# A change to a kernel

A Trainium2 kernel in raw Bass. Each change is traced through the code before it is run; then its result is given, and at the end why.

## The inputs

From the reference program:

~~~python
kernel_name = 'mk_adaln_d1_jaxref_r8_e7e124'
~~~

The reference program's inputs, by name, type and shape:

~~~text
L0_attn_hidden_states: float32 [8, 256, 128]
L0_attn_ln1_g: float32 [128]
L0_attn_ln1_b: float32 [128]
L0_attn_wq: float32 [128, 128]
L0_attn_bq: float32 [128]
L0_attn_wk: float32 [128, 128]
L0_attn_bk: float32 [128]
L0_attn_wv: float32 [128, 128]
L0_attn_bv: float32 [128]
L0_attn_wproj: float32 [128, 128]
L0_attn_bproj: float32 [128]
L0_attn_ln2_g: float32 [128]
L0_attn_ln2_b: float32 [128]
L0_attn_w1: float32 [128, 512]
L0_attn_b1: float32 [512]
L0_attn_w2: float32 [512, 128]
L0_attn_b2: float32 [128]
L0_ffn_Wg: float32 [8, 128, 128]
L0_ffn_Wu: float32 [8, 128, 128]
L0_ffn_Wd: float32 [8, 128, 128]
L0_ffn_Wr: float32 [128, 8]
L0_ffn_temperature: float32 [1]
L0_c: float32 [8, 128]
L0_wmod: float32 [128, 768]
~~~

## The kernel

This version passes the check below. Parts that the changes do not touch are left out, as marked.

~~~python
from contextlib import ExitStack
import concourse.bass as bass
from concourse import mybir
from concourse.alu_op_type import AluOpType as ALU
F32 = mybir.dt.float32
BF16 = mybir.dt.bfloat16
F32R = mybir.dt.float32r
ACT = mybir.ActivationFunctionType
AX_X = mybir.AxisListType.X
P = 128
B, S, D = 8, 256, 128
TPB = S // P
NT = B * TPB
NH, HD = 16, 8
H2 = NH // 2
WIN = 64
PAD = WIN // 4
LINE = S + 2 * PAD
TERMS = 6
DEEP = 3
ROWS = HD * TERMS
MROWS = ROWS + 2
VC = 2 * HD
FF = 4
E = 8
GT = 4
NG = NT // GT
GW = GT * P
LAG = 6
PIECES = 4
EPS = 1e-5
SCALE = float(HD) ** -0.5
CA, SA, GA, GB = range(4)
LN1G, LN1B, BQ, BK, BV, LN2G, LN2B, B1 = range(8)
ZONE_MID = 0.36787944117144233
ZONE_LOW = 0.21231792754821915
ZONE_HIGH = 0.5
EARLY = 5
def build(nc, x, wqkvp, w1, w2, wg, wu, wd, wr, temp, c_t, wmod, cols, rows, ident, alpha, vmask,
          earlier, out):
    ctx = ExitStack()
    def sb(name, shape, dt=F32):
        return ctx.enter_context(nc.sbuf_tensor(name, shape, dt))
    def sem(name):
        return ctx.enter_context(nc.semaphore(name))
    ahead_by = {}
    def counts_from(s, n):
        ahead_by[s.name] = n
        return s
    def after(s, n):
        return (max(n, 0) if isinstance(n, int) else n) + ahead_by.get(s.name, 0)
    def apart(eng):
        eng.sem_inc(waits_met, 1)
    def ds(i, n):
        return slice(i, i + n) if isinstance(i, int) else bass.ds(i, n)
    with ctx:
        wa = sb("wa", [P, 4, D])
        w1s = sb("w1s", [P, FF, P])
# ... lines 59 to 67 left out
        col = sb("col", [P, 7 + FF])
# ... lines 69 to 78 left out
        scb = sb("scb", [P, B, P])
# ... lines 80 to 97 left out
        prob = sb("prob", [P, 2, H2, 2, WIN])
        pvs = sb("pvs", [P, 4, P])
        rsum = sb("rsum", [P, NH, 2])
        fac = sb("fac", [P, NH, 2])
        ctxn = sb("ctxn", [P, 2, 2, D])
        ctxt = sb("ctxt", [P, S])
        xh2 = [sb(f"xh2{i}", [P, GT, D]) for i in range(2)]
        h2t = sb("h2t", [P, NT * P])
        resb = sb("resb", [P, GT, D])
        comb = sb("comb", [P, GT, D])
        rt = [sb(f"rt{i}", [P, NT, E]) for i in range(5)]
        rc = [sb(f"rc{i}", [P, NT, E, E]) for i in range(2)]
        gsign = sb("gsign", [P, B, D])
        rsm = [sb(f"rsm{i}", [P, NT]) for i in range(3)]
        sg = [sb(f"sg{i}", [P, GW]) for i in range(2)]
        acc = sb("acc", [P, GT, D])
        fin = sb("fin", [P, GT, D])
        with ExitStack() as attention:
            vb = [attention.enter_context(nc.sbuf_tensor(f"vb{i}", [P, 2, NH, 2, 2, VC], F32)) for i in range(2)]
            qst = [[attention.enter_context(nc.sbuf_tensor(f"qst{i}{eo}", [P, H2, LINE], BF16)) for eo in range(2)]
                   for i in range(DEEP)]
            kst = [attention.enter_context(nc.sbuf_tensor(f"kst{i}", [P, H2, LINE], BF16)) for i in range(DEEP)]
            parts_of = [attention.enter_context(nc.sbuf_tensor(f"parts{i}", [P, 3, 2, LINE], BF16)) for i in range(2)]
        gt = sb("gt", [P, FF, GW])
        wpart = sb("wpart", [P, 2, E, P], F32R)
        wrest = sb("wrest", [P, 2, E, P], F32R)
        h3part = sb("h3part", [P, NT * P], F32R)
        h3rest = sb("h3rest", [P, NT * P], F32R)
        h3t = sb("h3t", [P, NT * P])
        hh = [sb(f"hh{i}", [P, GW]) for i in range(E)]
        psa, psb = [ctx.enter_context(nc.psum_tensor(f"pair{i}", [P, 2, 512], F32)) for i in range(2)]
        bk = [pair[:, i, :] for pair in (psa, psb) for i in range(2)]
        bk += [ctx.enter_context(nc.psum_tensor(f"bank{i}", [P, 512], F32)) for i in range(4, 8)]
        (psv, pst), (w0b, w1b) = bk[4:6], bk[6:8]
        scr = nc.dram_tensor("stack_scratch", [B, 2, TERMS, P, LINE], BF16, kind="Internal").ap()
        waits_met = sem("waits_met")
        x_first, x_second, x_rest = sem("x_first"), sem("x_second"), sem("x_rest")
        c_loaded, wms_loaded = sem("c_loaded"), sem("wms_loaded")
        small_loaded, wa_loaded = sem("small_loaded"), sem("wa_loaded")
        late_loaded, moe_loaded = sem("late_loaded"), sem("moe_loaded")
# ... lines 138 to 144 left out
        mod_ready = sem("mod_ready")
# ... lines 146 to 156 left out
        v_done, v_ready = sem("v_done"), sem("v_ready")
        a_done, max_done = sem("a_done"), sem("max_done")
        mp_step = sem("mp_step")
        mt_done, mt_ready = sem("mt_done"), sem("mt_ready")
        mrow_ready = [sem(f"mrow_ready{i}") for i in range(2)]
        b_done, exp_done = sem("b_done"), sem("exp_done")
        pv_done = sem("pv_done")
        pvs_ready, pt_done = sem("pvs_ready"), sem("pt_done")
        norm_step = sem("norm_step")
        ctx_done, ctxt_ready = sem("ctx_done"), sem("ctxt_ready")
        proj_done, att_ready = sem("proj_done"), sem("att_ready")
        ln2_step, ln2_root = sem("ln2_step"), sem("ln2_root")
        gate_a_step, gate_b_step = sem("gate_a_step"), sem("gate_b_step")
        xh2_ready = sem("xh2_ready")
        t2_done, h2t_ready = sem("t2_done"), sem("h2t_ready")
        w1_done, gelu_done = sem("w1_done"), sem("gelu_done")
        w2_done = sem("w2_done")
        resb_ready = sem("resb_ready")
        comb_step = sem("comb_step")
        ln3_step, ln3_root = sem("ln3_step"), sem("ln3_root")
        t3_done, h3t_ready = sem("t3_done"), sem("h3t_ready")
        h3rest_ready = sem("h3rest_ready")
        wpart_ready, wrest_ready = sem("wpart_ready"), sem("wrest_ready")
        router_done = sem("router_done")
        rt_step, rt_exp = sem("rt_step"), sem("rt_exp")
        gate_done, up_done = sem("gate_done"), sem("up_done")
        silu_done, hh_ready = sem("silu_done"), sem("hh_ready")
        down_done = sem("down_done")
# ... lines 185 to 188 left out
                 h2t_ready, t2_done]
        for s in ahead:
            counts_from(s, 1)
        counts_from(out_stored, 16)
        def finish(eng, g):
            eng.wait_ge(acc_step, after(acc_step, GT * E * (g + 1)))
            eng.wait_ge(out_stored, after(out_stored, 16 * g))
            gb = modb[:, ds(2 * g, 2), GB:GB + 1, :].broadcast_to([P, 2, TPB, D])
            eng.tensor_tensor(fin[:].rearrange("p (b k) d -> p b k d", b=2),
                              acc[:].rearrange("p (b k) d -> p b k d", b=2), gb, ALU.mult).then_inc(fin_step, 1)
            eng.wait_ge(fin_step, after(fin_step, 2 * g + 1))
            eng.tensor_tensor(fin[:], fin[:], xs[:, ds(GT * g, GT), :], ALU.add).then_inc(fin_step, 1)
        def gate(eng, c, sign, step):
            eng.wait_ge(mod_ready, after(mod_ready, 2 * B))
            g_v = modb[:, :, c, :]
            eng.tensor_scalar(sign, g_v, 0.0, 0.5, ALU.is_ge, ALU.subtract).then_inc(step, 1)
            eng.wait_ge(step, after(step, 1))
            eng.tensor_tensor(g_v, g_v, sign, ALU.mult).then_inc(step, 1)
            eng.wait_ge(step, after(step, 2))
            eng.tensor_scalar(g_v, g_v, 0.125, 4.0, ALU.max, ALU.mult).then_inc(step, 1)
            eng.wait_ge(step, after(step, 3))
            eng.tensor_tensor(g_v, g_v, sign, ALU.mult).then_inc(step, 1)
            eng.wait_ge(step, after(step, 4))
        block = ctx.enter_context(nc.Block())
        def group_normed(b):
            return b - (B - NG + 1) if b >= B - NG + 1 else None
        @block.sync
        def _(sp):
            def write_terms(b, k):
                parts = parts_of[b % 2]
                queries = ((0, 3, parts[:, 0:1, 0, :].broadcast_to([P, 3, LINE])),
                           (3, 2, parts[:, 1:2, 0, :].broadcast_to([P, 2, LINE])),
                           (5, 1, parts[:, 2:3, 0, :]))
                keys = ((0, 3, parts[:, :, 1, :]), (3, 2, parts[:, 0:2, 1, :]), (5, 1, parts[:, 0:1, 1, :]))
                dst = scr[b, k].rearrange("t p n -> p t n")
                for t0, n, src in (queries, keys)[k]:
                    sp.dma_start(dst[:, t0:t0 + n, :], src).then_inc((q_written, k_written)[k][b % 2], 16)
            def write_parts(b):
                sp.wait_ge(parts_step, after(parts_step, 3 * (b + 1)))
                write_terms(b, 0)
                write_terms(b, 1)
            def read_stack(b, k, stack, written, ready):
                sp.wait_ge(written[b % 2], after(written[b % 2], 48 * (b // 2 + 1)))
                rows_of = scr[b, k].rearrange("t (d h) n -> (t d) h n", h=NH)
                for r in range(2):
                    sp.dma_start(stack[64 * r:64 * r + ROWS], rows_of[:, H2 * r:H2 * r + H2, :]).then_inc(ready, 16)
            def read_stacks(b):
                n = b % DEEP
                if b >= DEEP:
                    sp.wait_ge(b_done, after(b_done, 8 * (b - DEEP + 1)))
                read_stack(b, 0, qst[n][0], q_written, stack_ready[n])
                read_stack(b, 1, kst[n], k_written, stack_ready[n])
            def write_mrow(b, hf):
                sp.wait_ge(mt_ready, after(mt_ready, 2 * b + hf + 1))
                for par in range(2):
                    r, at = 64 * par + ROWS, 16 * par
                    sp.dma_start(qst[b % DEEP][hf][r:r + 2, :, 32 * hf:32 * hf + S],
                                 mt[hf][at:at + 16, :]
                                 ).then_inc(mrow_ready[hf], 16)
# ... lines 248 to 256 left out
            sp.dma_start(wa[:], wqkvp.rearrange("p (c d) -> p c d", c=4)).then_inc(wa_loaded, 16)
            sp.dma_start(xs[:, 2 * TPB:NT], x_v[:, 2 * TPB:NT]).then_inc(x_rest, 16)
            sp.wait_ge(warm_ready, after(warm_ready, 1))
            for n in range(DEEP):
# ... lines 261 to 277 left out
            def load_late():
                for dst, src in ((w1s, w1.rearrange("p (c d) -> p c d", c=FF)),
                                 (w2s, w2.rearrange("p (c d) -> p c d", c=FF))):
                    sp.dma_start(dst[:], src).then_inc(late_loaded, 16)
            def load_moe():
                for dst, src in ((wgs, wg.rearrange("p (e i) -> p e i", e=E)),
                                 (wus, wu.rearrange("p (e i) -> p e i", e=E)),
                                 (wds, wd.rearrange("p (e d) -> p e d", e=E)), (wrs, wr),
                                 (temps, temp.rearrange("(o n) -> o n", o=1).broadcast_to([P, 1])),
                                 (earl, earlier.rearrange("o e f -> o e f").broadcast_to([P, E, E]))):
                    sp.dma_start(dst[:], src).then_inc(moe_loaded, 16)
            def step(b):
                if b + 2 < B:
                    read_stacks(b + 2)
                if b + 1 < B:
                    write_mrow(b + 1, 0)
                if b + 3 < B:
                    write_parts(b + 3)
                if b + 1 < B:
                    write_mrow(b + 1, 1)
                if b == B - 3:
                    load_late()
                elif b == B - 2:
                    load_moe()
# ... lines 302 to 310 left out
        def _(pe):
            def keep_busy(n):
                for _ in range(n):
                    pe.matmul(psv[:, S:2 * S], ones[:, 0:P], ones[:], start=True, stop=True)
            def modulation(b, bank):
                pe.wait_ge(scb_ready, after(scb_ready, 1 if b < 2 else 2))
                pe.matmul(bank[:], scb[:, b, :], wms[:, 0:4, :], start=True, stop=True).then_inc(mod_done, 1)
            def transpose_x(b):
                pe.wait_ge(ln_dve, after(ln_dve, 14 * (b + 1)))
                for k in range(TPB):
                    m = pe.transpose(w0b[:, k * P:(k + 1) * P], x1h[:, k, :], idf[:])
                m.then_inc(xt_done, 1)
            def project_qk(b):
                n = b % 2
                pe.wait_ge(x1t_ready, after(x1t_ready, 2 * (b + 1)))
                pe.matmul(w0b[:, 0:LINE], wa[:, 0, :], x1t[n][:], start=True, stop=True)
                pe.matmul(w1b[:, 0:LINE], wa[:, 1, :], x1t[n][:], start=True, stop=True
                          ).then_inc(qk_done, 1)
            def project_v(b, eo):
                n = b % 2
                pe.wait_ge(x1v_ready, after(x1v_ready, b + 1))
                for sel in range(2):
                    j, at = 2 * eo + sel, 32 * eo + P * sel
                    m = pe.matmul(w0b[:, j * P:(j + 1) * P], x1v[n][:, at:at + P], wa[:, 2, :],
                                  start=True, stop=True)
                m.then_inc(v_done, 1)
            def spans(eo, sel):
                return [(half, 32 * (4 * sel + 2 * half + eo)) for half in range(2)]
# ... lines 339 to 368 left out
            def transpose_m(b, hf):
                pe.wait_ge(mp_step, after(mp_step, 4 * b + 2 * hf + 2))
                pe.wait_ge(norm_step, after(norm_step, 3 * (2 * b + hf - 2)))
                for sel in range(2):
                    m = pe.transpose(pst[0:32, 64 * sel:64 * sel + 64].bitcast(BF16),
                                     mp[:, sel].rearrange("p a c h -> p (a c h)"), idb[:])
                m.then_inc(mt_done, 1)
# ... lines 376 to 390 left out
            def turn_sums(b, eo):
                pe.wait_ge(pvs_ready, after(pvs_ready, 2 * b + eo + 1))
                pe.wait_ge(norm_step, after(norm_step, 3 * (2 * b + eo)))
                pe.wait_ge(mt_ready, after(mt_ready, min(2 * b + eo + 3, 2 * B)))
                for k in range(4):
                    m = pe.transpose(pst[:, k * P:(k + 1) * P], pvs[:, k, :], idf[:])
                m.then_inc(pt_done, 1)
            def gather_context(b):
                pe.wait_ge(norm_step, after(norm_step, 6 * (b + 1)))
                for eo in range(2):
                    for half in range(2):
                        at = 32 * eo + WIN * half
                        dst = w1b[:, at:at + 2 * P].rearrange("p (s q) -> p s q", s=2)[:, :, 0:WIN]
                        m = pe.matmul(dst, ctxn[:, eo, half, :], idf[:], start=(eo == half == 0), stop=True,
                                      skip_group_check=True)
                m.then_inc(ctx_done, 1)
            def project_out(b):
                pe.wait_ge(ctxt_ready, after(ctxt_ready, b + 1))
                for k in range(TPB):
                    m = pe.matmul(w1b[:, k * P:(k + 1) * P], ctxt[:, k * P:(k + 1) * P], wa[:, 3, :],
                                  start=True, stop=True)
                m.then_inc(proj_done, 1)
            def turn_tokens(g):
                pe.wait_ge(xh2_ready, after(xh2_ready, g + 1))
                if g < 2:
                    pe.wait_ge(max_done, after(max_done, 4 * B))
                else:
                    pe.wait_ge(h2t_ready, after(h2t_ready, g - 1))
                for k in range(GT):
                    m = pe.transpose(bk[g % 2][:, k * P:(k + 1) * P], xh2[g % 2][:, k, :], idf[:])
                m.then_inc(t2_done, 1)
            def first(g, c):
                pe.wait_ge(h2t_ready, after(h2t_ready, g + 1))
                if g:
                    pe.wait_ge(gelu_done, after(gelu_done, FF * (g - 1) + c + 1))
                elif c < 2:
                    pe.wait_ge(exp_done, after(exp_done, 4 * B))
                elif c == 2:
                    pe.wait_ge(norm_step, after(norm_step, 6 * B))
                pe.matmul(bk[2 + c][:], w1s[:, c, :], h2t[:, GW * g:GW * (g + 1)], start=True, stop=True
                          ).then_inc(w1_done, 1)
            for s in ahead:
                pe.sem_inc(s, 1)
            pe.sem_inc(out_stored, 16)
            pe.wait_ge(warm_ready, after(warm_ready, 1))
            keep_busy(18)
            pe.wait_ge(wms_loaded, after(wms_loaded, 16))
            modulation(0, bk[0])
            modulation(1, bk[1])
            pe.wait_ge(sc_step, after(sc_step, 3))
            for j in range(2):
                m = pe.matmul(w0b[:, B * j:B * j + B], wms[:, 4 + j, :], sce[:, 3, :], start=True, stop=True)
            m.then_inc(modt_done, 1)
# ... lines 444 to 452 left out
            modulation(5, bk[5])
            pe.wait_ge(mod_ready, after(mod_ready, 4))
            modulation(6, bk[0])
            modulation(7, bk[1])
            pe.wait_ge(qk_ready, after(qk_ready, 4))
            transpose_x(1)
            pe.wait_ge(mod_ready, after(mod_ready, 10))
            keep_busy(5)
            project_qk(1)
# ... lines 462 to 468 left out
            keep_busy(8)
            pe.wait_ge(mod_ready, after(mod_ready, 2 * B))
            scores_a(0, 0)
            project_qk(2)
# ... lines 473 to 542 left out
            def second(g, c):
                if c == 0 and g:
                    pe.wait_ge(comb_step, after(comb_step, 3 * g - 2))
                pe.wait_ge(gelu_done, after(gelu_done, FF * g + c + 1))
                for k in range(GT):
                    m = pe.matmul(bk[6][:, k * P:(k + 1) * P], gt[:, c, k * P:(k + 1) * P], w2s[:, c, :],
                                  start=(c == 0 and k == 0), stop=(c == FF - 1), skip_group_check=True)
                m.then_inc(w2_done, 1)
            def turn_normed(g, bank):
                pe.wait_ge(ln3_step, after(ln3_step, 13 * (g + 1)))
                if g < 2:
                    pe.wait_ge(h2t_ready, after(h2t_ready, NG))
                for k in range(GT):
                    m = pe.transpose(bank[:, k * P:(k + 1) * P], xh2[g % 2][:, k, :], idf[:])
                m.then_inc(t3_done, 1)
            def router(g):
                pe.wait_ge(h3t_ready, after(h3t_ready, 4 * (g + 1)))
                if g == 0:
                    pe.wait_ge(moe_loaded, after(moe_loaded, 96))
                for k in range(GT):
                    t = GT * g + k
                    m = pe.matmul(bk[7][:, E * t:E * t + E], h3t[:, t * P:(t + 1) * P], wrs[:], start=True, stop=True)
                m.then_inc(router_done, 1)
            def by_parts(bank, w, g, e):
                tokens, tokens_rest = h3part[:, ds(GW * g, GW)], h3rest[:, ds(GW * g, GW)]
                pe.matmul(bank[:], wpart[:, w, e, :], tokens_rest, start=True, stop=False)
                pe.matmul(bank[:], wrest[:, w, e, :], tokens, start=False, stop=False)
                return pe.matmul(bank[:], wpart[:, w, e, :], tokens, start=False, stop=True)
            def gate_up(g, e):
                u = E * g + e
                if e == 0:
                    pe.wait_ge(h3rest_ready, after(h3rest_ready, g + 1))
                pe.wait_ge(silu_done, after(silu_done, u - 1))
                by_parts(bk[e % 2], 0, g, e).then_inc(gate_done, 1)
                pe.wait_ge(hh_ready, after(hh_ready, u - 1))
                by_parts(bk[2 + e % 2], 1, g, e).then_inc(up_done, 1)
            def down(u, e):
                pe.wait_ge(hh_ready, after(hh_ready, u + 1))
                pe.wait_ge(acc_step, after(acc_step, GT * (u - 1)))
                for k in range(GT):
                    m = pe.matmul(bk[4 + e % 2][:, k * P:(k + 1) * P], hh[e][:, k * P:(k + 1) * P], wds[:, e, :],
                                  start=True, stop=True)
                m.then_inc(down_done, 1)
# ... lines 586 to 614 left out
        def _(act):
            def copy_mod(b, bank):
                act.wait_ge(mod_done, after(mod_done, b + 1))
                act.activation(modb[:, ds(b, 1), CA, :], bank[:, 0:D], ACT.Identity, bias=1.0).then_inc(mod_ready, 1)
                act.activation(modb[:, ds(b, 1), SA:, :], bank[:, D:4 * D], ACT.Copy).then_inc(mod_ready, 1)
            def copy_xt(b):
                n = b % 2
                act.wait_ge(xt_done, after(xt_done, b + 1))
                act.wait_ge(qk_done, after(qk_done, b - 1))
                act.wait_ge(x1v_ready, after(x1v_ready, b - 1))
                act.activation(x1t[n][:, PAD:PAD + S], w0b[:, 0:S], ACT.Identity, bias=col[:, LN1B:LN1B + 1],
                               scale=col[:, LN1G:LN1G + 1]).then_inc(x1t_ready, 1)
                ends = w0b[:, 0:2 * (S - PAD)].rearrange("p (a c) -> p a c", a=2)[:, :, 0:PAD]
                pads = x1t[n][:].rearrange("p (a c) -> p a c", a=2)
                act.activation(pads[:, 0, 0:PAD], ends[:, 0, :], ACT.Identity, bias=col[:, LN1B:LN1B + 1],
                               scale=col[:, LN1G:LN1G + 1])
                act.activation(pads[:, 1, LINE // 2 - PAD:], ends[:, 1, :], ACT.Identity,
                               bias=col[:, LN1B:LN1B + 1], scale=col[:, LN1G:LN1G + 1]).then_inc(x1t_ready, 1)
            def copy_qk(b):
                act.wait_ge(qk_done, after(qk_done, b + 1))
# ... lines 635 to 646 left out
            def copy_v(b):
                n = b % 2
                act.wait_ge(v_done, after(v_done, 2 * (b + 1)))
                act.wait_ge(pv_done, after(pv_done, 4 * (b - 1)))
                for eo in range(2):
                    for half in range(2):
                        p = slice(WIN * half, WIN * half + WIN)
                        src = w0b[p, 2 * P * eo:2 * P * (eo + 1)].rearrange("p (s h d) -> p s h d", s=2, d=HD)
                        dst = vb[n][p, eo, :, :, half, 0:HD].rearrange("p h s d -> p s h d")
                        act.activation(dst, src, ACT.Copy).then_inc(v_ready, 1)
            def exp(b, pair):
                act.wait_ge(b_done, after(b_done, 8 * b + 2 * pair + 2))
                act.wait_ge(pv_done, after(pv_done, 4 * b + pair - 1))
                act.activation(prob[:, :, :, pair % 2, :], psb[:].rearrange("p a (h q) -> p a h q", h=H2),
                               ACT.Exp).then_inc(exp_done, 1)
            def copy_ctxt(b):
                act.wait_ge(ctx_done, after(ctx_done, b + 1))
                act.wait_ge(proj_done, after(proj_done, b))
                act.activation(ctxt[:], w1b[:, PAD:PAD + S], ACT.Identity, bias=col[:, BV:BV + 1]
                               ).then_inc(ctxt_ready, 1)
            def copy_pv(b, eo):
                act.wait_ge(pv_done, after(pv_done, 4 * b + 2 * eo + 2))
                act.wait_ge(pt_done, after(pt_done, 2 * b + eo))
                act.activation(pvs[:], psv[:].rearrange("p (k q) -> p k q", q=P), ACT.Copy).then_inc(pvs_ready, 1)
            def copy_h2t(g):
                act.wait_ge(t2_done, after(t2_done, g + 1))
                act.activation(h2t[:, GW * g:GW * (g + 1)], bk[g % 2][:], ACT.Identity,
                               bias=col[:, LN2B:LN2B + 1], scale=col[:, LN2G:LN2G + 1]).then_inc(h2t_ready, 1)
            act.wait_ge(c_loaded, after(c_loaded, 16))
            act.activation(sce[:, 0, :], cts[:], ACT.Exp, scale=-1.0).then_inc(sc_exp, 1)
            copy_mod(0, bk[0])
            copy_mod(1, bk[1])
            act.wait_ge(modt_done, after(modt_done, 1))
            act.activation(modt[:, 0, :], w0b[:, 0:B], ACT.Copy).then_inc(modt_ready, 1)
            act.activation(modt[:, 1, :], w0b[:, B:2 * B], ACT.Identity, bias=1.0).then_inc(modt_ready, 1)
            copy_mod(2, bk[2])
            copy_mod(3, bk[3])
            act.wait_ge(small_loaded, after(small_loaded, 80))
            act.wait_ge(consts, after(consts, 2))
# ... lines 686 to 697 left out
            def step(b):
                ahead, prep, later = b + 1 < B, b + 3 < B, b + 4 < B
                exp(b, 0)
                if b == 0:
                    copy_xt(3)
                elif prep:
                    copy_qk(b + 3)
                if not ahead:
                    copy_h2t(0)
                exp(b, 1)
                if b == 0:
                    copy_qk(3)
                if b:
                    copy_ctxt(b - 1)
                copy_pv(b, 0)
                exp(b, 2)
                if ahead:
                    copy_v(b + 1)
                else:
                    copy_h2t(1)
                exp(b, 3)
                if later:
                    copy_xt(b + 4)
                if not ahead:
                    copy_h2t(2)
                copy_pv(b, 1)
            for b in range(B):
                step(b)
            def copy_h3t(g, bank):
                act.wait_ge(t3_done, after(t3_done, g + 1))
                for j in range(2):
                    b = 2 * g + j
                    for dst in (h3t[:, S * b:S * (b + 1)], h3part[:, S * b:S * (b + 1)]):
                        act.activation(dst, bank[:, S * j:S * (j + 1)], ACT.Identity, bias=modt[:, 0, b:b + 1],
                                       scale=modt[:, 1, b:b + 1]).then_inc(h3t_ready, 1)
            def weight_part(i):
                w, e = i % 2, E // 2 * (i // 2)
                act.activation(wpart[:, w, e:e + E // 2, :], (wgs, wus)[w][:, e:e + E // 2, :],
                               ACT.Copy).then_inc(wpart_ready, 1)
            def silu(u, e):
                act.wait_ge(gate_done, after(gate_done, u + 1))
                act.wait_ge(hh_ready, after(hh_ready, u - 1))
                act.activation(sg[e % 2][:], bk[e % 2][:], ACT.Silu).then_inc(silu_done, 1)
            for g in range(NG):
                for c in range(FF):
                    if g == 0 and c == 2:
                        copy_ctxt(B - 1)
                    act.wait_ge(w1_done, after(w1_done, FF * g + c + 1))
                    act.wait_ge(w2_done, after(w2_done, FF * (g - 1) + c + 1))
                    act.activation(gt[:, c, :], bk[2 + c][:], ACT.Gelu, bias=col[:, B1 + c:B1 + c + 1]
                                   ).then_inc(gelu_done, 1)
# ... lines 749 to 757 left out
                if g == 2:
                    copy_h3t(0, bk[0])
            def routing_exps(part, j):
                tiles = slice(*ROUTED[part])
                act.wait_ge(rt_step, after(rt_step, RT_ALL * part + (RT_DIST if j else 1)))
                for dst, factor in ((2, -1.0 / 0.1), (3, -1.0 / 0.3)) if j else ((1, -1.0),):
                    act.activation(rt[dst][:, tiles], rt[0][:, tiles], ACT.Exp, scale=factor).then_inc(rt_exp, 1)
            routing_exps(0, 0)
            routing_exps(0, 1)
# ... lines 767 to 782 left out
        def _(pool):
            def root(dst, src, n, s):
                pool.tensor_tensor(dst, src, mhalf[:, 0:n], ALU.pow).then_inc(s, 1)
            def two(ap):
                return ap.rearrange("p (o d) -> p o d", o=1).broadcast_to([P, TPB, D])
            def first_root_x(b):
                pool.wait_ge(ln_dve, after(ln_dve, 14 * b + 5))
                root(rs[:, 0:TPB], ve[:, 0:TPB], TPB, ln_pool)
            def norm_x(b):
                if b < EARLY:
                    pool.wait_ge(early_norm, after(early_norm, 2 * (b + 1)))
                    pool.sem_inc(ln_pool, 2)
                else:
                    pool.wait_ge(ln_dve, after(ln_dve, 14 * b + 7))
                    pool.wait_ge(mod_ready, after(mod_ready, 2 * (b + 1)))
                    pool.tensor_tensor(h1[:], xh[:], modb[:, ds(b, 1), CA, :].broadcast_to([P, TPB, D]), ALU.mult
                                       ).then_inc(ln_pool, 1)
                    pool.wait_ge(ln_pool, after(ln_pool, 5 * b + 2))
                    pool.tensor_tensor(h1[:], h1[:], modb[:, ds(b, 1), SA, :].broadcast_to([P, TPB, D]), ALU.add
                                       ).then_inc(ln_pool, 1)
                    pool.wait_ge(ln_pool, after(ln_pool, 5 * b + 3))
                pool.tensor_tensor(res[:, ds(TPB * b, TPB), :], h1[:], two(row[:, 0, :]), ALU.add
                                   ).then_inc(ln_pool, 1)
            def second_root_x(b):
                pool.wait_ge(ln_dve, after(ln_dve, 14 * b + 12))
                root(rs[:, 0:TPB], ve[:, 0:TPB], TPB, ln_pool)
            def root_tokens(g):
                pool.wait_ge(ln2_step, after(ln2_step, 9 * (g + 1)))
                root(rs[:, 0:GT], ve[:, 0:GT], GT, ln2_root)
            def copy_x1v(b):
                n = b % 2
                pool.wait_ge(x1t_ready, after(x1t_ready, 2 * (b + 1)))
                pool.wait_ge(v_done, after(v_done, 2 * (b - 1)))
                pool.tensor_copy(x1v[n][:, PAD:PAD + S], x1t[n][:, PAD:PAD + S]).then_inc(x1v_ready, 1)
            def cut_m(b, hf):
                pool.wait_ge(max_done, after(max_done, 4 * b + 2 * hf + 2))
                pool.wait_ge(mt_done, after(mt_done, 2 * b + hf))
                src = nm[:, 4 * hf:4 * hf + 4, :].rearrange("p (a s) h -> p s a h", a=2)
                high, low = mp[:, :, :, 0], mp[:, :, :, 1]
                pool.tensor_copy(high, src).then_inc(mp_step, 1)
                pool.wait_ge(mp_step, after(mp_step, 4 * b + 2 * hf + 1))
                pool.tensor_tensor(low, src, high, ALU.subtract).then_inc(mp_step, 1)
            pool.memset(ones[:], 1.0).then_inc(warm_ready, 1)
            pool.memset(mhalf[:], -0.5).then_inc(consts_pool, 1)
# ... lines 827 to 841 left out
            copy_x1v(1)
            first_root_x(3)
            cut_m(0, 0)
            norm_x(3)
            second_root_x(3)
            cut_m(0, 1)
            def bias_residual(g):
                if g == 0:
                    pool.wait_ge(att_ready, after(att_ready, 2))
                pool.wait_ge(comb_step, after(comb_step, 3 * g - 2))
                pool.tensor_tensor(resb[:], res[:, GT * g:GT * (g + 1), :],
                                   row[:, 1:2, :].broadcast_to([P, GT, D]), ALU.add).then_inc(resb_ready, 1)
            def step(b):
                group = group_normed(b)
                if b + 2 < B:
                    copy_x1v(b + 2)
                if b + 1 < B:
                    cut_m(b + 1, 0)
                if b == 0:
                    first_root_x(4)
                    norm_x(4)
                if b + 4 < B:
                    second_root_x(b + 4)
                if group is not None:
                    root_tokens(group)
                if b + 1 < B:
                    cut_m(b + 1, 1)
                else:
                    bias_residual(0)
                    gate(pool, GB, gsign[:], gate_b_step)
                if b + 5 < B:
                    first_root_x(b + 5)
                    norm_x(b + 5)
            for b in range(B):
                step(b)
            def token_rest(g):
                pool.wait_ge(h3t_ready, after(h3t_ready, 4 * (g + 1)))
                tokens = slice(GW * g, GW * (g + 1))
                pool.tensor_tensor(h3rest[:, tokens], h3t[:, tokens], h3part[:, tokens].bitcast(F32), ALU.subtract
                                   ).then_inc(h3rest_ready, 1)
            def weight_rest(i):
                w, e = i % 2, E // 2 * (i // 2)
                pool.wait_ge(wpart_ready, after(wpart_ready, i + 1))
                pool.tensor_tensor(wrest[:, w, e:e + E // 2, :], (wgs, wus)[w][:, e:e + E // 2, :],
                                   wpart[:, w, e:e + E // 2, :].bitcast(F32), ALU.subtract).then_inc(wrest_ready, 1)
            def root_normed(g):
                pool.wait_ge(ln3_step, after(ln3_step, 13 * g + 9))
                root(rs[:, 0:GT], ve[:, 0:GT], GT, ln3_root)
            def normed(g):
                pool.wait_ge(ln3_step, after(ln3_step, 13 * (g + 1)))
            root_tokens(NG - 1)
            pool.wait_ge(xh2_ready, after(xh2_ready, NG))
            weight_rest(0)
            bias_residual(1)
            root_normed(0)
            normed(0)
            weight_rest(1)
            bias_residual(2)
            weight_rest(2)
            root_normed(1)
            normed(1)
            weight_rest(3)
            bias_residual(3)
            token_rest(0)
            root_normed(2)
            normed(2)
            pool.wait_ge(hh_ready, after(hh_ready, 3))
            token_rest(1)
            root_normed(3)
            normed(3)
            token_rest(2)
            token_rest(3)
            with pool.Fori(0, NG - 1) as g:
                finish(pool, g)
        @block.vector
        def _(dve):
            def stats(src_of, s, base, n, st_, mv_, ve_):
                for k in range(n):
                    dve.bn_stats(st_[:, k, :], src_of(k)).then_inc(s, 1)
                dve.wait_ge(s, after(s, base + n))
                for k in range(n):
                    dve.bn_aggr(mv_[:, k, :], st_[:, k, :]).then_inc(s, 1)
                dve.wait_ge(s, after(s, base + 2 * n))
                dve.tensor_scalar(ve_, mv_[:, 0:n, 1], EPS, None, ALU.add).then_inc(s, 1)
            def standard(dst, src, mean, r):
                return dve.tensor_scalar(dst, src, mean, r, ALU.subtract, ALU.mult)
            def ln_a(b):
                stats(lambda k: xs[:, ds(TPB * b + k, 1), :], ln_dve, 14 * b, TPB, st, mv, ve[:, 0:TPB])
            def ln_b(b):
                dve.wait_ge(ln_pool, after(ln_pool, 5 * b + 1))
                for k in range(TPB):
                    standard(xh[:, k, :], xs[:, ds(TPB * b + k, 1), :], mv[:, k, 0:1], rs[:, k:k + 1]
                             ).then_inc(ln_dve, 1)
            def norm_early(b):
                dve.wait_ge(ln_dve, after(ln_dve, 14 * b + 7))
                dve.wait_ge(mod_ready, after(mod_ready, 2 * (b + 1)))
                dve.wait_ge(ln_pool, after(ln_pool, 5 * b - 1))
                dve.tensor_tensor(h1[:], xh[:], modb[:, b:b + 1, CA, :].broadcast_to([P, TPB, D]), ALU.mult
                                  ).then_inc(early_norm, 1)
                dve.wait_ge(early_norm, after(early_norm, 2 * b + 1))
                dve.tensor_tensor(h1[:], h1[:], modb[:, b:b + 1, SA, :].broadcast_to([P, TPB, D]), ALU.add
                                  ).then_inc(early_norm, 1)
            def ln_c(b):
                if b < EARLY:
                    dve.wait_ge(early_norm, after(early_norm, 2 * (b + 1)))
                else:
                    dve.wait_ge(ln_dve, after(ln_dve, 14 * b + 7))
                    dve.wait_ge(ln_pool, after(ln_pool, 5 * b + 3))
                stats(lambda k: h1[:, k, :], ln_dve, 14 * b + 7, TPB, st, mv, ve[:, 0:TPB])
            def ln_d(b):
                dve.wait_ge(ln_pool, after(ln_pool, 5 * b + 5))
                dve.wait_ge(xt_done, after(xt_done, b))
                for k in range(TPB):
                    standard(x1h[:, k, :], h1[:, k, :], mv[:, k, 0:1], rs[:, k:k + 1]).then_inc(ln_dve, 1)
            def spread_sc(b0, n):
                dve.tensor_copy(scb[:, b0:b0 + n, :],
                                sce[:, 3, b0:b0 + n].rearrange("p (b o) -> p b o", o=1).broadcast_to([P, n, P])
                                ).then_inc(scb_ready, 1)
            def cut_qk(b, half):
                parts = parts_of[b % 2]
                if half == 0:
                    dve.wait_ge(qk_ready, after(qk_ready, 4 * (b + 1)))
                    dve.tensor_tensor(qkr[:], qk[:], parts[:, 0], ALU.subtract).then_inc(parts_step, 1)
                else:
                    dve.wait_ge(parts_step, after(parts_step, 3 * b + 1))
                    dve.tensor_copy(parts[:, 1], qkr[:]).then_inc(parts_step, 1)
                    dve.wait_ge(parts_step, after(parts_step, 3 * b + 2))
                    dve.tensor_tensor(parts[:, 2], qkr[:], parts[:, 1], ALU.subtract).then_inc(parts_step, 1)
            def cut_first(k, step):
                parts = parts_of[0]
                dve.wait_ge(qk_ready, after(qk_ready, 2 if k else 4))
                dve.tensor_tensor(qkr[:, k, :], qk[:, k, :], parts[:, 0, k, :], ALU.subtract).then_inc(step, 1)
                dve.wait_ge(step, after(step, 1))
                dve.tensor_copy(parts[:, 1, k, :], qkr[:, k, :]).then_inc(step, 1)
                dve.wait_ge(step, after(step, 2))
                dve.tensor_tensor(parts[:, 2, k, :], qkr[:, k, :], parts[:, 1, k, :], ALU.subtract).then_inc(step, 1)
            def maxima(b, pair):
                dve.wait_ge(a_done, after(a_done, 8 * b + 2 * pair + 2))
                eo, sel = pair // 2, pair % 2
                dve.wait_ge(mp_step, after(mp_step, 4 * (b - 1) + 2 * eo + 2))
                groups = nm[:, 4 * eo:4 * eo + 4, :].rearrange("p (a s) h -> p a s h", a=2)[:, :, sel, :]
                dve.tensor_reduce(groups, psa[:].rearrange("p a (h k) -> p a h k", h=H2), AX_X, ALU.max,
                                  negate=True).then_inc(max_done, 1)
            def copy_odd(b):
                n = b % DEEP
                dve.wait_ge(stack_ready[n], after(stack_ready[n], 64 * (b // DEEP + 1)))
                dve.tensor_copy(qst[n][1][0:64 + ROWS], qst[n][0][0:64 + ROWS]).then_inc(odd_ready[n], 1)
            def copy_mt(b, hf):
                dve.wait_ge(mt_done, after(mt_done, 2 * b + hf + 1))
                dve.wait_ge(mrow_ready[hf], after(mrow_ready[hf], 32 * b))
                dve.tensor_copy(mt[hf][:], pst[0:32, 0:128].bitcast(BF16)).then_inc(mt_ready, 1)
            def normalise(b, eo):
                dve.wait_ge(pt_done, after(pt_done, 2 * b + eo + 1))
                base = 6 * b + 3 * eo
                sums = pst[:].rearrange("p (h f v) -> p h f v", h=NH, v=VC)
                dve.wait_ge(norm_step, after(norm_step, base))
                dve.reciprocal(rsum[:], sums[:, :, :, HD]).then_inc(norm_step, 1)
                dve.wait_ge(norm_step, after(norm_step, base + 1))
                dve.tensor_tensor(fac[:], rsum[:], alph[:, eo:eo + 1, :].broadcast_to([P, NH, 2]), ALU.mult
                                  ).then_inc(norm_step, 1)
                dve.wait_ge(norm_step, after(norm_step, base + 2))
                dve.wait_ge(ctx_done, after(ctx_done, b))
                dst = ctxn[:, eo, :, :].rearrange("p f (h d) -> p h f d", d=HD)
                f = fac[:].rearrange("p h (f o) -> p h f o", o=1)
                dve.tensor_tensor(dst, sums[:, :, :, 0:HD], f.broadcast_to([P, NH, 2, HD]), ALU.mult
                                  ).then_inc(norm_step, 1)
            def attention_out(b):
                dve.wait_ge(proj_done, after(proj_done, b + 1))
                dve.wait_ge(ln_pool, after(ln_pool, 5 * b + 4))
                tiles = res[:, ds(TPB * b, TPB), :]
                dve.tensor_tensor(tiles, w1b[:, 0:S].rearrange("p (k d) -> p k d", k=TPB), tiles, ALU.add
                                  ).then_inc(att_ready, 1)
            def ln2_stats(g):
                dve.wait_ge(att_ready, after(att_ready, 2 * (g + 1)))
                stats(lambda k: res[:, GT * g + k, :], ln2_step, 9 * g, GT, st, mv, ve[:, 0:GT])
            def normed_tokens(g):
                dve.wait_ge(ln2_root, after(ln2_root, g + 1))
                dve.wait_ge(t2_done, after(t2_done, g - 1))
                for k in range(GT):
                    t = GT * g + k
                    m = standard(xh2[g % 2][:, k, :], res[:, t, :], mv[:, k, 0:1], rs[:, k:k + 1])
                m.then_inc(xh2_ready, 1)
# ... lines 1024 to 1096 left out
            def step(b):
                ahead, prep, group = b + 1 < B, b + 3 < B, group_normed(b)
                if ahead:
                    maxima(b + 1, 0)
                if b == 1:
                    ln_b(5)
                normalise(b - 1, 1)
                if ahead:
                    maxima(b + 1, 1)
                if ahead:
                    copy_odd(b + 1)
                if b + 4 < B:
                    ln_c(b + 4)
                if prep:
                    cut_qk(b + 3, 0)
                if group is not None:
                    ln2_stats(group)
                if ahead:
                    copy_mt(b + 1, 0)
                if b + 4 < B:
                    ln_d(b + 4)
                if ahead:
                    maxima(b + 1, 2)
                else:
                    normed_tokens(group)
                normalise(b, 0)
                if ahead:
                    maxima(b + 1, 3)
                if b + 5 < B:
                    ln_a(b + 5)
                if prep:
                    cut_qk(b + 3, 1)
                attention_out(b - 1)
                if group is not None and ahead:
                    normed_tokens(group)
                if ahead:
                    copy_mt(b + 1, 1)
                if b + 5 < B:
                    ln_b(b + 5)
            first_step()
            for b in range(1, B):
                step(b)
            normalise(B - 1, 1)
            gate(dve, GA, rc[0][:].rearrange("p t e f -> p (t e f)").rearrange("p (b d) -> p b d", b=B), gate_a_step)
            attention_out(B - 1)
            ln2_stats(NG - 1)
            normed_tokens(NG - 1)
            def combine(g):
                dve.wait_ge(w2_done, after(w2_done, FF * (g + 1)))
                dve.wait_ge(resb_ready, after(resb_ready, g + 1))
                tiles = xs[:, GT * g:GT * (g + 1), :]
                dve.tensor_tensor(comb[:], bk[6][:].rearrange("p (k d) -> p k d", k=GT), resb[:], ALU.add
                                  ).then_inc(comb_step, 1)
                dve.wait_ge(comb_step, after(comb_step, 3 * g + 1))
                ga = modb[:, 2 * g:2 * g + 2, GA:GA + 1, :].broadcast_to([P, 2, TPB, D])
                comb_v = comb[:].rearrange("p (b k) d -> p b k d", b=2)
                dve.tensor_tensor(comb_v, comb_v, ga, ALU.mult).then_inc(comb_step, 1)
                dve.wait_ge(comb_step, after(comb_step, 3 * g + 2))
                dve.tensor_tensor(tiles, tiles, comb[:], ALU.add).then_inc(comb_step, 1)
                dve.wait_ge(comb_step, after(comb_step, 3 * g + 3))
            def ln3_stats(g):
                stats(lambda k: xs[:, GT * g + k, :], ln3_step, 13 * g, GT, st, mv, ve[:, 0:GT])
# ... lines 1159 to 1169 left out
            def product(u, e):
                dve.wait_ge(silu_done, after(silu_done, u + 1))
                dve.wait_ge(up_done, after(up_done, u + 1))
                dve.wait_ge(down_done, after(down_done, u - E + 1))
                dve.tensor_tensor(hh[e][:], sg[e % 2][:], bk[2 + e % 2][:], ALU.mult).then_inc(hh_ready, 1)
            def per_token(t, shape):
                return t.rearrange("p (t o) -> p t o", o=1).broadcast_to(shape)
            def route(part, step):
                t0, t1 = ROUTED[part]
                z, ex, wz, fb, inh = [t[:, t0:t1] for t in rt]
# ... lines 1180 to 1182 left out
                by_e, by_pair = [P, t1 - t0, E], [P, t1 - t0, E, E]
                dve.wait_ge(rt_step, after(rt_step, RT_ALL * part + step - 1))
                if step == 1:
                    dve.wait_ge(router_done, after(router_done, -(-t1 // GT)))
                    logits = bk[7][:, E * t0:E * t1].rearrange("p (t e) -> p t e", e=E)
                    m = dve.tensor_scalar(z, logits, rtemp[:], None, ALU.mult)
                elif step == 2:
                    dve.wait_ge(rt_exp, after(rt_exp, 3 * part + 1))
                    m = dve.tensor_scalar(ex, ex, 1.0, None, ALU.add)
                elif step == 3:
# ... lines 1193 to 1202 left out
                elif step == 8:
                    dve.wait_ge(rt_exp, after(rt_exp, 3 * part + 3))
                    m = dve.tensor_tensor(wz, wz, ex, ALU.mult)
                elif step == 9:
# ... lines 1207 to 1298 left out
def downs_after(u):
    first = E * (NG - 1)
    if u < first:
        return range(u - LAG, u - LAG + 1) if u >= LAG else range(0)
    done = [first - LAG + n for n in CATCH_UP]
    return range(done[u - first], done[u - first + 1])
CATCH_UP = (0, 1, 3, 4, 6, 7, 9, 11, LAG + E)
ROUTED = ((0, NT // 2), (NT // 2, NT))
RT_DIST = 6
RT_ALL = 27
FIRST_ROUTING = (9, 10, 11, 12, 13, 15, 20, 24)
SECOND_ROUTING = {13: range(1, 2), 14: range(2, 5), 15: range(5, 8), 16: range(8, 11), 17: range(11, 13),
                  18: range(13, 16), 19: range(16, 20), 20: range(20, 24), 21: range(24, 28)}
def kernel(**inputs):
# ... lines 1313 to 1350 left out
    args = [nc.dram_tensor(k, v.shape, mybir.dt.from_np(v.dtype), kind="ExternalInput").ap()
            for k, v in arrays.items()]
    args.append(nc.dram_tensor("out_x", (B, S, D), F32, kind="ExternalOutput").ap())
# ... lines 1354 to 1356 left out
~~~

## The check

Each version is built for the chip and then run in the instruction-level simulator with its race detector on. The run must end, and the outputs must be finite and agree with the reference within bounds. A version can fail by a data race, a semaphore race, a deadlock, NaN or inf, wrong values, a read of memory that it has not written, or a refusal by the build. The simulator fills memory that was never written with NaN and refuses most reads of bytes that still belong to an earlier tile. The race detector takes semaphore waits and drains, with what follows from them, as order. Queue order serves between TensorE's matmuls and transposes, except in the row-tile case below; on another engine it does not order a compute instruction's write after an earlier compute instruction's read, whatever the distance. It also counts as data races, when nothing orders them, two engines on one PSUM bank and 32-partition quadrant, reads included; two matmuls from different row tiles of one tiling mode into one bank and quadrant; and two Pool instructions in which different Q7 cores both read or both write the same 16 partitions, the cores being counted from each operand's start partition. A wait on an engine's compute instruction covers its earlier compute instructions. Most reads of SBUF or PSUM bytes last written under another tensor's name are refused, padding included.

## Change 1, to the kernel above

~~~diff
--- before.py
+++ after.py
@@ -107,7 +107,6 @@
         comb = sb("comb", [P, GT, D])
         rt = [sb(f"rt{i}", [P, NT, E]) for i in range(5)]
         rc = [sb(f"rc{i}", [P, NT, E, E]) for i in range(2)]
-        gsign = sb("gsign", [P, B, D])
         rsm = [sb(f"rsm{i}", [P, NT]) for i in range(3)]
         sg = [sb(f"sg{i}", [P, GW]) for i in range(2)]
         acc = sb("acc", [P, GT, D])
@@ -119,6 +118,10 @@
             kst = [attention.enter_context(nc.sbuf_tensor(f"kst{i}", [P, H2, LINE], BF16)) for i in range(DEEP)]
             parts_of = [attention.enter_context(nc.sbuf_tensor(f"parts{i}", [P, 3, 2, LINE], BF16)) for i in range(2)]
         gt = sb("gt", [P, FF, GW])
+        w1part = sb("w1part", [P, FF, P], F32R)
+        w1rest = sb("w1rest", [P, FF, P], F32R)
+        h2part = sb("h2part", [P, NT * P], F32R)
+        h2rest = sb("h2rest", [P, NT * P], F32R)
         wpart = sb("wpart", [P, 2, E, P], F32R)
         wrest = sb("wrest", [P, 2, E, P], F32R)
         h3part = sb("h3part", [P, NT * P], F32R)
@@ -169,6 +172,7 @@
         gate_a_step, gate_b_step = sem("gate_a_step"), sem("gate_b_step")
         xh2_ready = sem("xh2_ready")
         t2_done, h2t_ready = sem("t2_done"), sem("h2t_ready")
+        w1part_ready, w1rest_ready, h2rest_ready = sem("w1part_ready"), sem("w1rest_ready"), sem("h2rest_ready")
         w1_done, gelu_done = sem("w1_done"), sem("gelu_done")
         w2_done = sem("w2_done")
         resb_ready = sem("resb_ready")
@@ -198,17 +202,16 @@
                               acc[:].rearrange("p (b k) d -> p b k d", b=2), gb, ALU.mult).then_inc(fin_step, 1)
             eng.wait_ge(fin_step, after(fin_step, 2 * g + 1))
             eng.tensor_tensor(fin[:], fin[:], xs[:, ds(GT * g, GT), :], ALU.add).then_inc(fin_step, 1)
-        def gate(eng, c, sign, step):
-            eng.wait_ge(mod_ready, after(mod_ready, 2 * B))
+        def gate_part(eng, c, sign, step, part):
+            eng.wait_ge(step, after(step, part))
             g_v = modb[:, :, c, :]
-            eng.tensor_scalar(sign, g_v, 0.0, 0.5, ALU.is_ge, ALU.subtract).then_inc(step, 1)
-            eng.wait_ge(step, after(step, 1))
-            eng.tensor_tensor(g_v, g_v, sign, ALU.mult).then_inc(step, 1)
-            eng.wait_ge(step, after(step, 2))
-            eng.tensor_scalar(g_v, g_v, 0.125, 4.0, ALU.max, ALU.mult).then_inc(step, 1)
-            eng.wait_ge(step, after(step, 3))
-            eng.tensor_tensor(g_v, g_v, sign, ALU.mult).then_inc(step, 1)
-            eng.wait_ge(step, after(step, 4))
+            if part == 0:
+                eng.wait_ge(mod_ready, after(mod_ready, 2 * B))
+                eng.tensor_scalar(sign, g_v, 0.0, 0.5, ALU.is_ge, ALU.subtract).then_inc(step, 1)
+            elif part == 2:
+                eng.tensor_scalar(g_v, g_v, 0.125, 4.0, ALU.max, ALU.mult).then_inc(step, 1)
+            else:
+                eng.tensor_tensor(g_v, g_v, sign, ALU.mult).then_inc(step, 1)
         block = ctx.enter_context(nc.Block())
         def group_normed(b):
             return b - (B - NG + 1) if b >= B - NG + 1 else None
@@ -420,15 +423,18 @@
                     m = pe.transpose(bk[g % 2][:, k * P:(k + 1) * P], xh2[g % 2][:, k, :], idf[:])
                 m.then_inc(t2_done, 1)
             def first(g, c):
-                pe.wait_ge(h2t_ready, after(h2t_ready, g + 1))
+                pe.wait_ge(w1rest_ready, after(w1rest_ready, 1))
+                pe.wait_ge(h2rest_ready, after(h2rest_ready, g + 1))
                 if g:
                     pe.wait_ge(gelu_done, after(gelu_done, FF * (g - 1) + c + 1))
                 elif c < 2:
                     pe.wait_ge(exp_done, after(exp_done, 4 * B))
                 elif c == 2:
                     pe.wait_ge(norm_step, after(norm_step, 6 * B))
-                pe.matmul(bk[2 + c][:], w1s[:, c, :], h2t[:, GW * g:GW * (g + 1)], start=True, stop=True
-                          ).then_inc(w1_done, 1)
+                tokens, tokens_rest = h2part[:, GW * g:GW * (g + 1)], h2rest[:, GW * g:GW * (g + 1)]
+                pe.matmul(bk[2 + c][:], w1part[:, c, :], tokens_rest, start=True, stop=False)
+                pe.matmul(bk[2 + c][:], w1rest[:, c, :], tokens, start=False, stop=False)
+                pe.matmul(bk[2 + c][:], w1part[:, c, :], tokens, start=False, stop=True).then_inc(w1_done, 1)
             for s in ahead:
                 pe.sem_inc(s, 1)
             pe.sem_inc(out_stored, 16)
@@ -670,7 +676,10 @@
                 act.activation(pvs[:], psv[:].rearrange("p (k q) -> p k q", q=P), ACT.Copy).then_inc(pvs_ready, 1)
             def copy_h2t(g):
                 act.wait_ge(t2_done, after(t2_done, g + 1))
-                act.activation(h2t[:, GW * g:GW * (g + 1)], bk[g % 2][:], ACT.Identity,
+                tokens = slice(GW * g, GW * (g + 1))
+                act.activation(h2t[:, tokens], bk[g % 2][:], ACT.Identity,
+                               bias=col[:, LN2B:LN2B + 1], scale=col[:, LN2G:LN2G + 1])
+                act.activation(h2part[:, tokens], bk[g % 2][:], ACT.Identity,
                                bias=col[:, LN2B:LN2B + 1], scale=col[:, LN2G:LN2G + 1]).then_inc(h2t_ready, 1)
             act.wait_ge(c_loaded, after(c_loaded, 16))
             act.activation(sce[:, 0, :], cts[:], ACT.Exp, scale=-1.0).then_inc(sc_exp, 1)
@@ -716,6 +725,9 @@
                 else:
                     copy_h2t(1)
                 exp(b, 3)
+                if b == B - 2:
+                    act.wait_ge(late_loaded, after(late_loaded, 32))
+                    act.activation(w1part[:], w1s[:], ACT.Copy).then_inc(w1part_ready, 1)
                 if later:
                     copy_xt(b + 4)
                 if not ahead:
@@ -851,6 +863,11 @@
                 pool.wait_ge(comb_step, after(comb_step, 3 * g - 2))
                 pool.tensor_tensor(resb[:], res[:, GT * g:GT * (g + 1), :],
                                    row[:, 1:2, :].broadcast_to([P, GT, D]), ALU.add).then_inc(resb_ready, 1)
+            def normed_rest(g):
+                pool.wait_ge(h2t_ready, after(h2t_ready, g + 1))
+                tokens = slice(GW * g, GW * (g + 1))
+                pool.tensor_tensor(h2rest[:, tokens], h2t[:, tokens], h2part[:, tokens].bitcast(F32), ALU.subtract
+                                   ).then_inc(h2rest_ready, 1)
             def step(b):
                 group = group_normed(b)
                 if b + 2 < B:
@@ -868,7 +885,12 @@
                     cut_m(b + 1, 1)
                 else:
                     bias_residual(0)
-                    gate(pool, GB, gsign[:], gate_b_step)
+                    pool.wait_ge(w1part_ready, after(w1part_ready, 1))
+                    pool.tensor_tensor(w1rest[:], w1s[:], w1part[:].bitcast(F32), ALU.subtract).then_inc(w1rest_ready, 1)
+                    for g in range(NG - 1):
+                        normed_rest(g)
+                if 3 <= b < 7:
+                    gate_part(pool, GB, scb[:], gate_b_step, b - 3)
                 if b + 5 < B:
                     first_root_x(b + 5)
                     norm_x(b + 5)
@@ -893,6 +915,7 @@
             pool.wait_ge(xh2_ready, after(xh2_ready, NG))
             weight_rest(0)
             bias_residual(1)
+            normed_rest(NG - 1)
             root_normed(0)
             normed(0)
             weight_rest(1)
@@ -911,6 +934,7 @@
             normed(3)
             token_rest(2)
             token_rest(3)
+            pool.wait_ge(gate_b_step, after(gate_b_step, 4))
             with pool.Fori(0, NG - 1) as g:
                 finish(pool, g)
         @block.vector
@@ -1137,7 +1161,10 @@
             for b in range(1, B):
                 step(b)
             normalise(B - 1, 1)
-            gate(dve, GA, rc[0][:].rearrange("p t e f -> p (t e f)").rearrange("p (b d) -> p b d", b=B), gate_a_step)
+            gate_sign = rc[0][:].rearrange("p t e f -> p (t e f)").rearrange("p (b d) -> p b d", b=B)
+            for part in range(4):
+                gate_part(dve, GA, gate_sign, gate_a_step, part)
+            dve.wait_ge(gate_a_step, after(gate_a_step, 4))
             attention_out(B - 1)
             ln2_stats(NG - 1)
             normed_tokens(NG - 1)
~~~

### Trace

1. The diff, hunk by hunk.
 - `gsign` [P, B, D] F32 is removed (4096 bytes a partition).
 - `w1part`, `w1rest` [P, FF, P] and `h2part`, `h2rest` [P, NT*P] in F32R are added after the `attention` stack closes.
 - Three semaphores are added: `w1part_ready`, `w1rest_ready`, `h2rest_ready`.
 - `gate` becomes `gate_part`, one instruction per call, with its wait in front.
 - `first` uses three F32R matmuls into `bk[2 + c]` and waits on `w1rest_ready` and `h2rest_ready`.
 - `copy_h2t` writes `h2t` and then `h2part`, with one increment.
 - The ACT step at b == B-2 makes `w1part` from `w1s`.
 - Pool gains `normed_rest`, `w1rest`, gate parts at b = 3..6 with `scb` as sign, `normed_rest(NG - 1)` in the tail and a final wait on `gate_b_step`.
 - DVE runs the four GA parts in a row, then waits for 4.

2. Space. NT = 16, so `h2part` and `h2rest` take 8192 bytes each; `w1part` and `w1rest` take 2048 each. Together that is 20480 bytes, less 4096 for `gsign`: net 16384 bytes.
 - Where do they lie? `attention` is a nested `with`, so its bytes are free when `gt` is allocated. `vb`: 2*8*2*2*16 = 1024 floats = 4096 bytes, two of them 8192. LINE = 256+32 = 288. `qst`: 8*288*2 = 4608 bytes, six of them 27648. `kst`: three, 13824. `parts`: 3*2*288*2 = 3456, two of them 6912. Total 56576.
 - After it: `gt` is 4*512*4 = 8192; `wpart` and `wrest` 2*8*128*4 = 8192 each; `h3part`, `h3rest`, `h3t` 8192 each; `hh` 8*2048 = 16384. Before the change 65536, after it 86016.
 - The base total cannot be formed, because lines 59 to 67, 69 to 78 and 80 to 97 are left out. Whether 16 KiB fits is open. The build's limit is about 208 KiB.

3. Estimate of the printed and inferable part. `wa` 2048, `w1s` 2048, `w2s` 2048, `wgs`, `wus`, `wds` 4096 each, `xs` 8192, `res` 8192, `modb` 8*4*128*4 = 16384, `wms` 6*512 = 3072, `scb` 4096, `x1t` and `x1v` 1152 each, two of each, 4608, `qk` and `qkr` 2304 each, `xh`, `h1`, `x1h` 1024 each, `ones` about 1024, `prob` 2*8*2*64*4 = 8192, `pvs` 2048, `ctxn` 2048, `ctxt` 1024, `xh2` 4096, `h2t` 8192, `resb`, `comb` 4096, `rt` 2560, `rc` 8192, `sg` 4096, `acc`, `fin` 4096, smaller items a few KiB.
 - These add to roughly 118 to 124 KiB. With 84 KiB for the tail the sum is about 202 to 208 KiB, near the limit. Itemised: 2048*3 = 6144; +12288 = 18432; +16384 (xs, res) = 34816; +16384 = 51200; +3072+4096 = 58368; +4608+4608 = 67584; +3072+1024 = 71680; +8192+2048+2048+1024 = 84992; +4096+8192+4096 = 101376; +2560+8192+4096+4096 = 120320. Identities, `row`, `mt`, `mp`, `nm` and the smaller items add perhaps 4 to 6 KB. The tail is 86016, giving 206336 plus 4 to 6 KB, around 211000, against about 208 KiB. The sizes of unseen buffers are guesses, so no finding rests here. Removing `gsign` and reusing `scb` fits a sum that just holds.

4. Overlay hazard: do the new tensors alias attention buffers still in use? Attention bytes run 0..56576 from the stack's base in this order: vb 0..8192, `qst` 8192..35840, `kst` 35840..49664, `parts` 49664..56576. New layout: `gt` 0..8192, `w1part` 8192..10240, `w1rest` 10240..12288, `h2part` 12288..20480, `h2rest` 20480..28672, `wpart` 28672..36864, `wrest` 36864..45056, `h3part` 45056..53248, `h3rest` 53248..61440, and the rest beyond.
 - `w1part` lies over `qst00` (8192..12800), as does `w1rest`; `h2part` lies over `qst00`, `qst01` (12800..17408) and `qst10` (17408..22016). `h2rest` lies over `qst10`, `qst11` (22016..26624) and `qst20` (26624..31232).

5. `w1part` is written in ACT step B-2 = 6, after `exp(6, 3)`. Who uses `qst[0]` then? b % 3 == 0 gives b = 0, 3, 6. `exp(6, 3)` waits `b_done` >= 8*6+8 = 56, so all score matmuls of `scores_b` for batch 6 are done, taking the printed count of 8 per batch. `read_stacks(9)` does not exist. `copy_odd(6)` read `qst00` before those matmuls (the odd stack feeds them), and `write_mrow(6, *)` wrote it before they read it. Scores A of batch 6 ran earlier on the same PE queue.
 - Is batch 7 on `qst[0]`? 7 % 3 = 1, so it uses `qst1*`, at 17408..26624. `w1part` and `w1rest` stay clear of it.
 - Order to DMA and DVE users: PE's batch 6 work waited on `mrow_ready` and `odd_ready` in lines that are left out, which the passing kernel needs for its own reads. This closes for `w1part`.

6. `h2part` (12288..20480) touches `qst10`, which batch 7 uses. Its first write is `copy_h2t(0)` in the ACT step b = 7, called after `exp(7, 0)` and before `exp(7, 1)`. In `exp(7, 0)` the wait is `b_done` >= 8*7 + 0 + 2 = 58; the full batch needs 64.
 - What does `copy_h2t(0)` write? `tokens` = 0..512, 2048 bytes: 12288..14336. That covers the end of `qst00` and the start of `qst01`, both batch 6. Clear, since `b_done` reached 56.
 - `copy_h2t(1)` writes 14336..16384, over `qst01`, batch 6. Clear.
 - `copy_h2t(2)` writes 16384..18432, touching `qst10` from 17408. It is called after `exp(7, 3)`, whose wait is `b_done` >= 64. All batch 7 score reads are over. Clear, and `copy_h2t(3)` follows later.

7. `h2rest` group g at 20480 + 2048g: g = 0 is 20480..22528, over `qst10` and `qst11`, batch 7. Pool writes it in step 7, after `bias_residual(0)`, the `w1rest` subtract and the wait `h2t_ready` >= 1 (plus offset). Is it ordered after batch 7's score matmuls?
 - Pool waits at that point: `cut_m(7, 1)` in step 6 waited `max_done` >= 4*7+4 = 32, so `scores_a` of batch 7 is finished. `root_tokens(2)` in step 7 waits `ln2_step` 27. `w1part_ready` >= 1 covers ACT through `exp(6, 3)`. `h2t_ready` >= 1 is ACT after `exp(7, 0)`, i.e. `b_done` >= 58 only.
 - `scores_b` for batch 7 reads `qst10` for eo = 0 and `qst11` for eo = 1. The parts for eo = 1, counted 61..64, are waited for only by `exp(7, 2)` and `exp(7, 3)`.
 - Does `root_tokens(2)` help? `ln2_stats(2)` waits `att_ready` >= 6, batch 5's attention. No later.
 - So `normed_rest(0)` would write 20480..22528 while PE may still read `qst10` (last columns) or `qst11` (22016 on, its first 512 bytes) for pairs 1 to 3.

8. Question: do other waits close it? `ln2_step` 27 comes from DVE step 7 (group_normed(7) = 7-5 = 2), `ln2_stats(2)`, placed after `normalise(6, 1)`. `bias_residual(0)` waits `att_ready` 2 and `comb_step` -2 → 0. `copy_h2t(0)` waits `t2_done` >= 1; PE's `turn_tokens(0)` waits `xh2_ready` >= 1 and `max_done` >= 4*8 = 32. Where `turn_tokens(0)` sits in PE's queue relative to `scores_b(7, ...)` is in lines 473 to 542, left out.
 - `turn_tokens(0)` writes bk[0], while scores B go to `psb`. `exp(7, 1)` is behind `copy_h2t(0)` in the ACT queue. `psb` is one pair of banks, and a score pair p+1 of the 4 must wait for `exp(7, p)`. `exp(7, 1)` is issued on ACT after `copy_h2t(0)`, so pairs 2 and 3 (eo = 1) cannot be written until ACT has run `exp(7, 1)`, which comes after `copy_h2t(0)` has been issued.
 - Hence at `h2t_ready` = 1 the eo = 1 scores cannot have run: pair 2 needs `exp_done` 4*7+2 = 30. Pool, released by that increment, then writes over `qst11` with its scores still to come. This is not merely unordered: the reads at 22016..22528 (partitions 0..49 and 64..113) are likely to come after the write.

9. Test of the address base. It assumes nested contexts release LIFO and reuse from the same base; `with ExitStack() as attention` exists for just that. Padding does not move any of these sizes, all being multiples of 32 bytes. Before the change, step 7 of Pool wrote only `gsign` and `resb`, outside the overlay, and `weight_rest(0)` waited for `xh2_ready` >= 4, past attention. The new `normed_rest` calls in step 7 lack such a wait.
 - `normed_rest(1)`, 22528..24576, is over `qst11` too, released by `copy_h2t(1)` after `exp(7, 2)` (`b_done` >= 62), with pair 3 still open.

10. Remaining places.
 - `w1rest` at 10240..12288 is over `qst00`, ordered by `w1part_ready`.
 - `gate_part` at b = 3: `mod_ready` >= 16 is a full count; `scb` was last read by `modulation(7)`, covered through `mod_done` and ACT. Pool parts 1 to 3 wait 1 to 3, the tail waits 4.
 - GB in `modb` is read only by `gate_part` and `finish`; `rc[0]` on DVE keeps its four waits.
 - F32R operands are written as F32R by ACT and Pool; `h2t` has one ACT increment after both writes, and a wait covers earlier ones. `first` keeps one start per bank.
 - PE's `first(0, 0)` waits `h2rest_ready`, fed by Pool step 7, which needs DVE, ACT and PE progress. If `first(0, ...)` sits late in PE's queue, no cycle shows.

11. Weighing. Space is close but not determinable from the printed lines. The strongest finding is `normed_rest(0)` writing `h2rest` over `qst10`/`qst11` bytes while batch 7's eo = 1 scores have not been read, with no wait from PE's `b_done` 64 to Pool. The race detector should report it first; a refused read of foreign bytes is the next possibility. The forecast is a data race.

Verdict before the run: it fails with a data race (chance of passing: 14 in 100).

### Result

The version failed with a data race.

~~~text
RaceCondition: Single-core race (core 0)
WRITE(w1part) without proper synchronization with prior op WRITE(vb1) which is Activation instruction #150, but this WRITE is only synchronized with Activation instructions through #149.
Prior Instruction I-4484 : ACT Activation wait:S[pv_done]>=25 out=[dt.float32@vb1_set:[[2048, 64], [32, 2], [64, 16], [1, 8]]] in=[dt.float32@bank6_set:[[512, 64], [1, 256]], 0, 1, 0] func=ActivationFunctionType.Copy  update:S[v_ready]++1
Current Instruction I-4492 : ACT Activation wait:S[late_loaded]>=32 out=[dt.float32r@w1part_set:[[512, 128], [1, 512]]] in=[dt.float32@w1s_set:[[512, 128], [1, 512]], 0, 1, 0] func=ActivationFunctionType.Copy  update:S[w1part_ready]++1
~~~

## Trying a fix

The message puts the ACT write of `w1part` over `vb1`. The prior op waits `pv_done` >= 25, which is 4*6 plus the offset of 1, so it is in `copy_v(7)`. The current op is the copy after `exp(6, 3)`. The printed row of `vb1` is 2048 floats: NH is 16, so each `vb` takes 8192 bytes, not 4096. Hence `vb1` lies at 8192..16384 and the attention stack ends at 64768. With the new tensors after `gt`, `w1part`, `w1rest` and groups 0 and 1 of `h2part` replace values that batch 7's PV matmuls still need. `h2rest` reaches `qst10` as well. An added wait would leave the early copy no room before those reads. The four tensors need bytes outside the stack, and behind `hh` they start at 65536.

~~~diff
--- before.py
+++ after.py
@@ -119,8 +119,4 @@
             parts_of = [attention.enter_context(nc.sbuf_tensor(f"parts{i}", [P, 3, 2, LINE], BF16)) for i in range(2)]
         gt = sb("gt", [P, FF, GW])
-        w1part = sb("w1part", [P, FF, P], F32R)
-        w1rest = sb("w1rest", [P, FF, P], F32R)
-        h2part = sb("h2part", [P, NT * P], F32R)
-        h2rest = sb("h2rest", [P, NT * P], F32R)
         wpart = sb("wpart", [P, 2, E, P], F32R)
         wrest = sb("wrest", [P, 2, E, P], F32R)
@@ -129,4 +125,8 @@
         h3t = sb("h3t", [P, NT * P])
         hh = [sb(f"hh{i}", [P, GW]) for i in range(E)]
+        w1part = sb("w1part", [P, FF, P], F32R)
+        w1rest = sb("w1rest", [P, FF, P], F32R)
+        h2part = sb("h2part", [P, NT * P], F32R)
+        h2rest = sb("h2rest", [P, NT * P], F32R)
         psa, psb = [ctx.enter_context(nc.psum_tensor(f"pair{i}", [P, 2, 512], F32)) for i in range(2)]
         bk = [pair[:, i, :] for pair in (psa, psb) for i in range(2)]
~~~

The tail still ends at 86016, a total the build has already accepted. `gt` through `hh` return to the offsets of the passing kernel, and the four early-written tensors lie at 65536..86016, clear of the attention stack's 64768 bytes. No semaphore count changes. What remains is a fault hidden by the first: a wait in the unseen PE order around `first`, or an unseen user of `scb` or the GB gate. The printed waits show no cycle, so a pass is likely. Chance of passing: 85 in 100.

The patched version passed the check.

The pass confirms that moving the four tensors behind `hh` removes the overlap; it was not run on a chip. The patch cures the fault, adds no wait and keeps the whole change; peak space is unchanged. "The four tensors need bytes outside the stack" is too strong: `qst00` at 16384..20992 is dead after `exp(6, 3)` and could hold `w1part` and `w1rest`. `h2rest` meets `qst10` only in groups 2 and 3, ordered behind `exp(7, 3)`.

## Why change 1 failed

The deciding rule, from the code and the check: a tensor allocated after a closed stack may lie on its bytes; where it does, its first write must be ordered by waits or explicit drains after every old user of those bytes, and ACT queue order does not count. Before the change `wpart` held those bytes; its first write is called in left-out lines, but `weight_part` is defined behind ACT's loop over `step(b)`, so it came after the `pv_done` wait of `copy_pv(7, 1)`. A chip would get wrong results, as the value products of batch 7 follow `exp(7, ...)`, queued behind the early copy (not run; their reads are left out).

The trace in hindsight. Right outcome, wrong cause. Steps 7 and 8 decided it.
- 2: `vb` "1024 floats = 4096 bytes" used 8 for `NH` = 16: 8192 each; "Total 56576" is 64768.
- 4: "`w1part` lies over `qst00`": `vb1`, as is `w1rest`; `qst00` starts at 16384. `h2part` lies over `vb1` and `qst00`, `h2rest` over `qst00`, `qst01` and `qst10`.
- 5: "This closes for `w1part`" is false: `w1part` and `w1rest` overwrite batch 7's V. "stay clear of it" holds for `qst1*`, which lies at 25600..34816, not 17408..26624.
- 6: groups 0 and 1 called "batch 6" and "Clear": `vb1`, batch 7. Group 2 is on `qst00`, not `qst10`; no part of `h2part` touches `qst10`.
- 7, 8, 11: `normed_rest(0)` on "`qst10`/`qst11`": `qst00`/`qst01`, batch 6, whose score reads are over.
- 9: `normed_rest(1)` "over `qst11` too": `qst01`. Pool wrote "only `gsign` and `resb`": also `modb` and `rs`.
- 10: `w1rest` "over `qst00`, ordered": `vb1`, unordered against its readers.

Step 3 guessed unseen sizes; the failing version had already been built with the same peak, which settles space. The alleged `h2rest` race was none.

To carry over. When tensors are added after a closed allocation stack, compute each old tensor's bytes from the constants and check every overlapped one, V buffers included, for its last reader and writer before the first new write.
